# A change to a kernel

A Trainium2 kernel in Tile for eight cores. Each change is traced through the code before it is run; then its result is given, and at the end why.

## The inputs

From the reference program:

~~~python
kernel_name = 'mk_metaformer_d1_conv_nhwc512_r4_e845f2'
~~~

The reference program's inputs, by name, type and shape, before any split over the cores:

~~~text
x: bfloat16 [4, 32, 32, 128]
L0_conv_qkv_w: bfloat16 [384, 128]
L0_conv_qkv_b: bfloat16 [384]
L0_conv_proj_w: bfloat16 [128, 128]
L0_conv_proj_b: bfloat16 [128]
L0_ffn_gate_w: bfloat16 [8, 128]
L0_ffn_gate_b: bfloat16 [8]
L0_ffn_sw1: bfloat16 [2, 512, 128]
L0_ffn_sb1: bfloat16 [2, 512]
L0_ffn_sw2: bfloat16 [2, 128, 512]
L0_ffn_sb2: bfloat16 [2, 128]
L0_ffn_rw1: bfloat16 [8, 512, 128]
L0_ffn_rb1: bfloat16 [8, 512]
L0_ffn_rw2: bfloat16 [8, 128, 512]
L0_ffn_rb2: bfloat16 [8, 128]
~~~

## The kernel

This version passes the check below.

~~~python
import contextlib
import numpy as np
from concourse import mybir
F32 = mybir.dt.float32
BF16 = mybir.dt.bfloat16
ALU = mybir.AluOpType
ACT = mybir.ActivationFunctionType
AX = mybir.AxisListType
def input_shard_spec():
    return {"x": (("core_a", "core_b"), "hbm", None, None)}
def _consts():
    ch = np.arange(128)
    c = ch % 8
    n = np.arange(64)
    i, j = (n % 32) // 4, 2 * (n % 4) + n // 32
    inv = 1.0 / 10000.0 ** (np.arange(0, 4, 2, dtype=np.float32) / 4.0)
    pos = np.where(c[:, None] < 4, i[None, :], j[None, :]).astype(np.float32)
    ang = pos * inv[(c % 4) // 2][:, None].astype(np.float32)
    cos = np.cos(ang)
    sin = np.sin(ang) * np.where(c % 2 == 0, -1.0, 1.0)[:, None]
    p = np.arange(128)
    hmask = ((ch // 8) % 4)[:, None] == np.arange(4)[None, :]
    gmask = (p // 64)[:, None] == np.arange(2)[None, :]
    iota8 = np.broadcast_to(np.arange(8), (128, 8))
    parts = [cos, sin, hmask, gmask, iota8]
    return np.concatenate([np.asarray(a, np.float32) for a in parts], axis=1)
def kernel(tc, ins, outs):
    nc = tc.nc
    x = ins["x"]
    out = outs[0]
    cst_np = _consts()
    NCST = cst_np.shape[1]
    cst_d = nc.inline_tensor(cst_np, name="cst_tab")
    with contextlib.ExitStack() as es:
        pool = es.enter_context(tc.sbuf_pool(name="sb", bufs=1))
        work = es.enter_context(tc.sbuf_pool(name="wk", bufs=2))
        psM = es.enter_context(tc.psum_pool(name="psM", bufs=1))
        NB = {"s": 4, "v": 1, "w": 1, "m": 2}
        def pm(shape, dt=F32, tag="m"):
            return psM.tile(shape, dt, tag=tag, name="ps_" + tag, bufs=NB[tag])
        xs = pool.tile([128, 4, 128], BF16, name="xs")
        nc.scalar.dma_start(out=xs[:].rearrange("p k c -> p (k c)"),
                            in_=x.rearrange("b r (j k) c -> (b r j) (k c)", k=4))
        qkvT = pool.tile([128, 384], BF16, name="qkvT")
        nc.sync.dma_start_transpose(out=qkvT[:].rearrange("p (o r) -> p o r", o=1), in_=ins["L0_conv_qkv_w"][:, :])
        cst = pool.tile([128, NCST], F32, name="cst")
        nc.scalar.dma_start(out=cst[:], in_=cst_d[:, :])
        w1p = pool.tile([128, 10, 512], BF16, name="w1p")
        w1T = pool.tile([128, 10, 512], BF16, name="w1T")
        w2T = pool.tile([128, 4, 10, 128], BF16, name="w2T")
        wpT = pool.tile([128, 128], BF16, name="wpT")
        nc.sync.dma_start_transpose(
            out=w1T[:, 0:2].rearrange("p e f -> p (e f)").rearrange("p (o r) -> p o r", o=1),
            in_=ins["L0_ffn_sw1"][:, :, :].rearrange("e f d -> (e f) d"))
        nc.sync.dma_start_transpose(out=wpT[:].rearrange("p (o r) -> p o r", o=1), in_=ins["L0_conv_proj_w"][:, :])
        for h in range(2):
            nc.sync.dma_start_transpose(
                out=w1T[:, 2 + 4 * h:6 + 4 * h].rearrange("p e f -> p (e f)").rearrange("p (o r) -> p o r", o=1),
                in_=ins["L0_ffn_rw1"][4 * h:4 * h + 4, :, :].rearrange("e f d -> (e f) d"))
        nc.sync.dma_start_transpose(
            out=w2T[:, :, 0:2].rearrange("p c e d -> p c (e d)"),
            in_=ins["L0_ffn_sw2"][:, :, :].rearrange("e d f -> (e d) f"))
        for h in range(2):
            nc.sync.dma_start_transpose(
                out=w2T[:, :, 2 + 4 * h:6 + 4 * h].rearrange("p c e d -> p c (e d)"),
                in_=ins["L0_ffn_rw2"][4 * h:4 * h + 4, :, :].rearrange("e d f -> (e d) f"))
        ident = pool.tile([128, 128], BF16, name="ident")
        nc.gpsimd.memset(ident[:], 0.0)
        mhalf = pool.tile([128, 2], F32, name="mhalf")
        nc.gpsimd.memset(mhalf[:], -0.5)
        bqkv = pool.tile([3, 128], BF16, name="bqkv")
        nc.gpsimd.dma_start(out=bqkv[:], in_=ins["L0_conv_qkv_b"][:].rearrange("(a d) -> a d", a=3))
        nc.gpsimd.affine_select(out=ident[:], in_=ident[:], compare_op=ALU.not_equal, fill=1.0, base=0,
                                pattern=[[-1, 128]], channel_multiplier=1)
        sel3 = pool.tile([3, 128], BF16, name="sel3")
        nc.gpsimd.memset(sel3[:], 0.0)
        nc.gpsimd.affine_select(out=sel3[:], in_=sel3[:], compare_op=ALU.not_equal, fill=1.0, base=-2,
                                pattern=[[0, 128]], channel_multiplier=1)
        va = pool.tile([128, 4, 16, 2, 9], BF16, name="va")
        nc.vector.memset(va[:], 0.0)
        on = [pool.tile([128, 2, 2, 128], BF16, name=f"on{w}") for w in range(2)]
        nc.vector.memset(on[0][:], 0.0)
        for g in range(2):
            nc.vector.memset(va[64 * g:64 * g + 64, :, :, g, 8:9], 1.0)
        ones = pool.tile([2, 128], BF16, name="ones")
        nc.vector.memset(ones[:], 1.0)
        tT = pool.tile([128, 2, 256], BF16, name="tT")
        gw = pool.tile([8, 128], BF16, name="gw")
        gb = pool.tile([8, 1], BF16, name="gb")
        gwp = pool.tile([8, 128], BF16, name="gwp")
        bp = pool.tile([1, 128], BF16, name="bp")
        sb2 = pool.tile([2, 128], BF16, name="sb2")
        rb2 = pool.tile([8, 128], BF16, name="rb2")
        def late_pool_work():
            nc.gpsimd.dma_start(out=bp[:], in_=ins["L0_conv_proj_b"][:].rearrange("(a d) -> a d", a=1))
            nc.gpsimd.memset(on[1][:], 0.0)
            nc.gpsimd.memset(tT[96:128], 1.0)
            nc.gpsimd.dma_start(out=w1p[127:128, 0:2], in_=ins["L0_ffn_sb1"][:, :].rearrange("(o e) f -> o e f", o=1))
            nc.gpsimd.dma_start(out=w1p[127:128, 2:10], in_=ins["L0_ffn_rb1"][:, :].rearrange("(o e) f -> o e f", o=1))
            nc.gpsimd.dma_start(out=gw[:], in_=ins["L0_ffn_gate_w"][:, :])
            nc.gpsimd.dma_start(out=gb[:], in_=ins["L0_ffn_gate_b"][:].rearrange("(a d) -> a d", d=1))
            nc.gpsimd.dma_start(out=sb2[:], in_=ins["L0_ffn_sb2"][:, :])
            nc.gpsimd.dma_start(out=rb2[:], in_=ins["L0_ffn_rb2"][:, :])
            nc.gpsimd.tensor_scalar(out=gwp[:, 0:127], in0=gw[:, 0:127], scalar1=gw[:, 127:128], scalar2=None, op0=ALU.subtract)
            nc.gpsimd.tensor_copy(gwp[:, 127:128], gb[:])
        hmask = cst[:, 128:132]
        iota8 = cst[:, 134:142]
        mt = pool.tile([128, 128], BF16, name="mt")
        istk = pool.tile([128, 64], BF16, name="istk")
        gmask = pool.tile([128, 2, 8], BF16, name="gmask")
        cs = pool.tile([128, 2, 64], BF16, name="cs")
        def late_dve_setup():
            nc.vector.tensor_copy(cs[:], cst[:, 0:128].rearrange("p (a n) -> p a n", a=2))
            nc.vector.tensor_copy(gmask[:], cst[:, 132:134].unsqueeze(2).broadcast_to([128, 2, 8]))
            nc.vector.tensor_tensor(out=istk[:], in0=ident[:, 0:64], in1=ident[:, 64:128], op=ALU.add)
            nc.vector.tensor_scalar(out=mt[:], in0=ident[:], scalar1=ident[:, 127:128], scalar2=None, op0=ALU.subtract)
        qksw = pool.tile([128, 256], BF16, name="qksw")
        a3 = qkvT[:, 0:256].rearrange("p (a t) -> p a t", t=2)
        b3 = qksw[:].rearrange("p (a t) -> p a t", t=2)
        nc.vector.tensor_copy(b3[:, :, 0:1], a3[:, :, 1:2])
        nc.vector.tensor_copy(b3[:, :, 1:2], a3[:, :, 0:1])
        bsw = pool.tile([3, 128], BF16, name="bsw")
        a3 = bqkv[:].rearrange("p (a t) -> p a t", t=2)
        b3 = bsw[:].rearrange("p (a t) -> p a t", t=2)
        nc.vector.tensor_copy(b3[:, :, 0:1], a3[:, :, 1:2])
        nc.vector.tensor_copy(b3[:, :, 1:2], a3[:, :, 0:1])
        pb = pm([128, 64], BF16)
        nc.tensor.transpose(pb[:, 0:3], bqkv[:], ident[0:3, 0:3])
        nc.tensor.transpose(pb[:, 4:7], bsw[:], ident[0:3, 0:3])
        bT = pool.tile([128, 8], F32, name="bT")
        nc.vector.tensor_copy(bT[:, 0:7], pb[:, 0:7])
        def layernorm(src, eps):
            st = work.tile([128, 2, 6], F32, name="st")
            mv = work.tile([128, 2, 2], F32, name="mv")
            for t in range(2):
                nc.vector.bn_stats(out=st[:, t], in_=src[:, t])
            for t in range(2):
                nc.vector.bn_aggr(out=mv[:, t], in_=st[:, t])
            rs = work.tile([128, 2], F32, name="rs")
            ve = work.tile([128, 2], F32, name="ve")
            nc.vector.tensor_scalar(out=ve[:], in0=mv[:, :, 1], scalar1=eps, scalar2=None, op0=ALU.add)
            nc.gpsimd.tensor_tensor(out=rs[:], in0=ve[:], in1=mhalf[:], op=ALU.pow)
            xn = work.tile([128, 2, 128], BF16, name="xn")
            for t in range(2):
                nc.vector.tensor_scalar(out=xn[:, t], in0=src[:, t], scalar1=mv[:, t, 0:1], scalar2=rs[:, t:t + 1],
                                        op0=ALU.subtract, op1=ALU.mult)
            return xn
        xT = pool.tile([128, 4, 128], BF16, name="xT")
        x1 = pool.tile([128, 2, 2, 128], F32, name="x1")
        cw = pool.tile([128, 2, 2, 8], F32, name="cw")
        cwT = pool.tile([8, 2, 2, 128], BF16, name="cwT")
        gwT = pool.tile([128, 8], BF16, name="gwT")
        identg = ident[:].rearrange("p (i g j) -> p g i j", g=4, j=4)
        def ln1(w):
            xn = layernorm(xs[:, w::2], 1e-6)
            pt = pm([128, 4, 2, 32], BF16)
            for t in range(2):
                nc.tensor.matmul(pt[:, :, t].rearrange("c g (i j) -> c g i j", j=4), lhsT=xn[:, t], rhs=identg, is_transpose=True, start=True, stop=True)
            nc.scalar.copy(xT[:, 2 * w:2 * w + 2].rearrange("c t n -> c (t n)"), pt[:].rearrange("c g k n -> c (g k n)"))
        def qkv(w):
            rot = {}
            for qk in (1, 0):
                pr = pm([128, 2, 256])
                rhs = xT[:, 2 * w:2 * w + 2].rearrange("c t n -> c (t n)")
                nc.tensor.matmul(pr[:, 0], lhsT=qkvT[:, 128 * qk:128 * qk + 128], rhs=rhs, start=True, stop=True)
                nc.tensor.matmul(pr[:, 1], lhsT=qksw[:, 128 * qk:128 * qk + 128], rhs=rhs, start=True, stop=True)
                qb = work.tile([128, 2, 4, 64], BF16, name="qb")
                for a in range(2):
                    nc.scalar.activation(out=qb[:, a].rearrange("c t n -> c (t n)"), in_=pr[:, a], func=ACT.Identity,
                                         bias=bT[:, 4 * a + qk:4 * a + qk + 1])
                tt = work.tile([128, 2, 4, 64], BF16, name="tt")
                for a in range(2):
                    nc.vector.tensor_tensor(out=tt[:, a], in0=qb[:, a], in1=cs[:, a].unsqueeze(1).broadcast_to([128, 4, 64]),
                                            op=ALU.mult)
                r = work.tile([128, 4, 64], BF16, name=f"rot{qk}")
                nc.vector.tensor_tensor(out=r[:], in0=tt[:, 0], in1=tt[:, 1], op=ALU.add)
                rot[qk] = r
                if qk == 1:
                    km = work.tile([128, 4, 4, 64], BF16, name="km")
                    for j in range(4):
                        if j < 3:
                            nc.vector.tensor_scalar(out=km[:, j], in0=r[:], scalar1=hmask[:, j:j + 1], scalar2=None, op0=ALU.mult)
                        else:
                            nc.scalar.activation(out=km[:, j], in_=r[:], func=ACT.Copy, scale=hmask[:, j:j + 1])
            pv = pm([128, 2, 128])
            for t in range(2):
                nc.tensor.matmul(pv[:, t], lhsT=xT[:, 2 * w + t], rhs=qkvT[:, 256:384], start=True, stop=False)
                nc.tensor.matmul(pv[:, t], lhsT=sel3[:], rhs=bqkv[:], start=False, stop=True)
            for g in range(2):
                sl = slice(64 * g, 64 * g + 64)
                nc.scalar.copy(va[sl, 2 * w:2 * w + 2, :, g, 0:8], pv[sl].rearrange("p t (h d) -> p t h d", d=8))
            return rot[0], km
        last_exp = [None]
        def st_a(w, b, r, f):
            qr, km = f
            rr = slice(64 * b + 32 * r, 64 * b + 32 * r + 32)
            s1 = pm([128, 2, 4, 64], tag="s")
            for T in range(2):
                for g in range(2):
                    nc.tensor.matmul(s1[64 * g:64 * g + 64, T], lhsT=qr[rr, 2 * T + g], rhs=km[rr, :, 2 * T + g],
                                     start=(T == 0), stop=(T == 1), skip_group_check=True)
            s2 = pm([128, 2, 4, 64], tag="s")
            for T in range(2):
                for j in range(4):
                    for g in range(2):
                        nc.tensor.matmul(s2[64 * g:64 * g + 64, T, j], lhsT=km[rr, j, 2 * T + g], rhs=qr[rr, 2 * T + g],
                                         start=(T == 0 and j == 0), stop=False, skip_group_check=True)
            nm = work.tile([128, 8], BF16, name="nm", bufs=3)
            nc.vector.tensor_reduce(out=nm[:], in_=s1[:].rearrange("p t j m -> p (t j) m"), axis=AX.X, op=ALU.max, negate=True)
            nm2 = work.tile([128, 2, 8], BF16, name="nm2", bufs=3)
            nc.vector.tensor_tensor(out=nm2[:], in0=nm[:].unsqueeze(1).broadcast_to([128, 2, 8]), in1=gmask[:], op=ALU.mult)
            return s2, nm2
        def st_b(s2, nm2):
            for k in range(8):
                for g in range(2):
                    nc.tensor.matmul(s2[64 * g:64 * g + 64, k // 4, k % 4], lhsT=nm2[:, g, k:k + 1].broadcast_to([128, 64]),
                                     rhs=istk[:], start=False, stop=True, skip_group_check=True)
            E = work.tile([128, 2, 4, 64], BF16, name="E", bufs=3)
            last_exp[0] = nc.scalar.activation(out=E[:], in_=s2[:], func=ACT.Exp, scale=float(8.0 ** -0.5))
            return E
        def st_c(w, b, r, E, pav):
            sl = slice(64 * b, 64 * b + 64)
            for T in range(2):
                for j in range(4):
                    hp = 4 * r + j
                    nc.tensor.matmul(pav[sl, T, hp], lhsT=E[:, T, j, :],
                                     rhs=va[:, 2 * w + T, 8 * b + hp].rearrange("p g d -> p (g d)"), start=True, stop=True)
            if r == 1:
                rc = work.tile([128, 32], F32, name="rc")
                nc.vector.reciprocal(out=rc[sl], in_=pav[sl].rearrange("p t h (g d) -> p (t h g) d", d=9)[:, :, 8])
                for T in range(2):
                    pd = pav[sl, T].rearrange("p h (g d) -> p h g d", d=9)
                    nc.vector.tensor_tensor(
                        out=on[w][sl, T, :, 64 * b:64 * b + 64].rearrange("p g (h d) -> p h g d", d=8),
                        in0=pd[:, :, :, 0:8],
                        in1=rc[sl, 16 * T:16 * T + 16].rearrange("p (h g o) -> p h g o", g=2, o=1).broadcast_to([64, 8, 2, 8]),
                        op=ALU.mult)
        def attn_end(w):
            pT = pm([128, 2, 8, 4, 4])
            for T in range(2):
                for g in range(2):
                    for k in range(2):
                        nc.tensor.matmul(pT[:, k, :, 2 * T + g], lhsT=on[w][:, T, g],
                                         rhs=istk[:, 32 * k:32 * k + 32].rearrange("p (i j) -> p i j", j=4), start=True, stop=True)
            aT = work.tile([128, 2, 128], BF16, name="aT")
            nc.scalar.copy(aT[:].rearrange("c k p -> c (k p)"), pT[:].rearrange("c k i g j -> c (k i g j)"))
            pp = pm([128, 2, 128])
            for k in range(2):
                nc.tensor.matmul(pp[:, k], lhsT=aT[:, k], rhs=wpT[:], start=True, stop=False)
                nc.tensor.matmul(pp[:, k], lhsT=ones[0:1, :], rhs=bp[:], start=False, stop=True)
            nc.vector.tensor_tensor(out=x1[:, w], in0=pp[:], in1=xs[:, w::2], op=ALU.add)
            tn = layernorm(x1[:, w], 1e-5)
            pt2 = pm([128, 2, 128], BF16)
            for k in range(2):
                nc.tensor.transpose(pt2[:, k], tn[:, k], ident[:])
            nc.scalar.copy(tT[0:127, w].rearrange("c (t p) -> c t p", t=2), pt2[0:127])
        def gate(w):
            pl = pm([128, 2, 8])
            for dc in range(2):
                nc.tensor.matmul(pl[:, dc], lhsT=tT[:, w, 128 * dc:128 * dc + 128], rhs=gwT[:], start=True, stop=True)
            lg = work.tile([128, 2, 8], F32, name="lg")
            nc.vector.tensor_copy(lg[:], pl[:])
            mx = work.tile([128, 2, 8], F32, name="mx")
            ix = work.tile([128, 2, 8], mybir.dt.uint32, name="ix")
            for dc in range(2):
                nc.vector.max(out=mx[:, dc], in_=lg[:, dc])
            lm = work.tile([128, 2, 8], F32, name="lm")
            nc.vector.tensor_tensor(out=lm[:], in0=lg[:], in1=mx[:, :, 0:1].broadcast_to([128, 2, 8]), op=ALU.subtract)
            th = work.tile([128, 2, 8], F32, name="th")
            nc.scalar.activation(out=th[:], in_=lm[:], func=ACT.Tanh, scale=0.5)
            for dc in range(2):
                nc.vector.max_index(out=ix[:, dc], in_max=mx[:, dc], in_values=lg[:, dc])
            ixf = work.tile([128, 2, 2], F32, name="ixf")
            nc.vector.tensor_copy(ixf[:], ix[:, :, 0:2])
            sel = work.tile([128, 2, 2, 8], F32, name="sel")
            for k in range(2):
                nc.vector.tensor_tensor(out=sel[:, k], in0=iota8.unsqueeze(1).broadcast_to([128, 2, 8]),
                                        in1=ixf[:, :, k:k + 1].broadcast_to([128, 2, 8]), op=ALU.is_equal)
            nc.vector.tensor_tensor(out=sel[:, 0], in0=sel[:, 0], in1=sel[:, 1], op=ALU.add)
            den = work.tile([128, 2, 8], F32, name="den")
            nc.vector.tensor_scalar(out=den[:], in0=th[:], scalar1=-1.0, scalar2=1.0, op0=ALU.mult, op1=ALU.add)
            nc.vector.reciprocal(out=den[:], in_=den[:])
            ex = work.tile([128, 2, 8], F32, name="ex")
            nc.vector.scalar_tensor_tensor(out=ex[:], in0=th[:], scalar=1.0, in1=den[:], op0=ALU.add, op1=ALU.mult)
            sm = work.tile([128, 2], F32, name="sm")
            nc.vector.tensor_reduce(out=sm[:], in_=ex[:], axis=AX.X, op=ALU.add)
            nc.vector.reciprocal(out=sm[:], in_=sm[:])
            nc.vector.tensor_tensor(out=ex[:], in0=ex[:], in1=sel[:, 0], op=ALU.mult)
            nc.vector.tensor_tensor(out=cw[:, w], in0=ex[:], in1=sm[:].unsqueeze(2).broadcast_to([128, 2, 8]), op=ALU.mult)
            cwb = work.tile([128, 2, 8], BF16, name="cwb")
            nc.vector.tensor_copy(cwb[:], cw[:, w])
            pc = pm([128, 2, 128], BF16)
            for dc in range(2):
                nc.tensor.transpose(pc[0:8, dc], cwb[:, dc], ident[:])
            nc.vector.tensor_copy(cwT[:, w], pc[0:8])
        allo = pool.tile([128, 8, 2, 256], BF16, name="allo")
        groups = [list(range(8))]
        def moe(w):
            acc = work.tile([128, 2, 128], F32, name="acc")
            ob = work.tile([128, 2, 128], BF16, name="ob")
            ysh = pm([128, 2, 128], tag="v")
            def g1(e):
                hs = work.tile([128, 4, 256], BF16, name="hs", bufs=3)
                for c2 in range(2):
                    hp = pm([128, 2, 256], tag="s")
                    for c in range(2):
                        cc = 2 * c2 + c
                        nc.tensor.matmul(hp[:, c], lhsT=w1p[:, e, 128 * cc:128 * cc + 128], rhs=tT[:, w], start=True, stop=True)
                    ge = nc.scalar.activation(out=hs[:, 2 * c2:2 * c2 + 2], in_=hp[:], func=ACT.Gelu)
                    if w == 0 and e == 0 and c2 == 0:
                        tc.add_manual_dep(ge.ins, last_exp[0].ins.name,
                                          mybir.DependencyInfo(mybir.DependencyClass.NoSync, mybir.DependencyReason.DATA),
                                          reason="one table switch")
                return hs
            def g2(e, hs):
                y = ysh if e < 2 else pm([128, 2, 128])
                for t in range(2):
                    for c in range(4):
                        nc.tensor.matmul(y[:, t], lhsT=hs[:, c, 128 * t:128 * t + 128], rhs=w2T[:, c, e],
                                         start=(c == 0 and (e >= 2 or (e == 0 and t == 0))), stop=(c == 3 and e != 0),
                                         skip_group_check=True)
                if e == 1:
                    for t in range(2):
                        nc.tensor.matmul(y[:, t], lhsT=ones[0:2, :], rhs=sb2[:], start=False, stop=False, skip_group_check=True)
                        nc.tensor.matmul(y[:, t], lhsT=cwT[:, w, t], rhs=rb2[:], start=False, stop=True, skip_group_check=True)
                    nc.vector.tensor_tensor(out=acc[:], in0=y[:], in1=x1[:, w], op=ALU.add)
                if e >= 2:
                    for t in range(2):
                        dst = ob if e == 9 else acc
                        nc.vector.scalar_tensor_tensor(out=dst[:, t], in0=y[:, t], scalar=cw[:, w, t, e - 2:e - 1],
                                                       in1=acc[:, t], op0=ALU.mult, op1=ALU.add)
            prev = g1(0)
            for e in range(1, 10):
                cur = g1(e)
                g2(e - 1, prev)
                prev = cur
            g2(9, prev)
            return ob
        outv = out.rearrange("b h w c -> (b h w c)").rearrange("(r p k c) -> p r k c", r=8, k=4, c=128)
        def send(w, ob):
            with tc.collective(replica_groups=groups, shared_outs=[allo[:, :, w]], sems=1) as cc:
                (recv,) = cc.sems
                cc.remote_dma_broadcast_einops(allo[:, :, w], ob[:].rearrange("p t c -> p (t c)"), remote_sem=recv,
                                               repeat="R p f -> S p R f")
                cc.wait_inc(recv, 16, acquire=[allo[:, :, w]])
            for k in range(2):
                nc.sync.dma_start(out=outv[:, :, w + 2 * k], in_=allo[:, :, w, 128 * k:128 * k + 128])
        ln1(0)
        late_dve_setup()
        f = [qkv(0), None]
        items = [(w, b, r) for w in range(2) for b in range(2) for r in range(2)]
        pavs = {}
        A, B = {}, {}
        def w1prep(e):
            pw = pm([128, 512], tag="w")
            nc.tensor.matmul(pw[:], lhsT=mt[:], rhs=w1T[:, e], start=True, stop=True)
            nc.scalar.copy(w1p[0:127, e], pw[0:127])
        for step in range(len(items) + 2):
            if step < len(items):
                w, b, r = items[step]
                A[step] = st_a(w, b, r, f[w])
            if step == 0:
                ln1(1)
                late_pool_work()
                f[1] = qkv(1)
            if 1 <= step <= len(items):
                B[step - 1] = st_b(*A.pop(step - 1))
            if step >= 2:
                w, b, r = items[step - 2]
                if (b, r) == (0, 0):
                    pavs[w] = pm([128, 2, 8, 18], tag="v")
                st_c(w, b, r, B.pop(step - 2), pavs[w])
                if (b, r) == (1, 1):
                    attn_end(w)
                    if w == 0:
                        late = pool.tile([1, 1], F32, name="late")
                        late_ins = nc.gpsimd.tensor_copy(late[:], x1[0:1, 0, 0, 0:1]).ins
                        tc.hold_ready_signals(groups, behind=late_ins)
        pg = pm([128, 8], BF16)
        nc.tensor.transpose(pg[:], gwp[:], ident[0:8, 0:8])
        nc.vector.tensor_copy(gwT[:], pg[:])
        for e in range(10):
            w1prep(e)
        gate(0)
        gate(1)
        o0 = moe(0)
        send(0, o0)
        o1 = moe(1)
        send(1, o1)
~~~

## The check

Each version is built for the chip and then run in the instruction-level simulator with its race detector on. The run must end, and the outputs must be finite and agree with the reference within bounds. A version can fail by a data race, a semaphore race, a deadlock, NaN or inf, wrong values, a read of memory that it has not written, or a refusal by the build. The simulator fills memory that was never written with NaN and refuses most reads of bytes that still belong to an earlier tile. Tile gives a tile its slot at its first write; tiles of one tag take their slots in the order in which the code first writes them, while other ready work may be reordered; a deadlock over slots is found when the kernel is built.

## Change 1, to the kernel above

~~~diff
--- before.py
+++ after.py
@@ -6,6 +6,7 @@
 ALU = mybir.AluOpType
 ACT = mybir.ActivationFunctionType
 AX = mybir.AxisListType
+PE, DVE, ACTE = mybir.EngineType.PE, mybir.EngineType.DVE, mybir.EngineType.Activation
 def input_shard_spec():
     return {"x": (("core_a", "core_b"), "hbm", None, None)}
 def _consts():
@@ -22,7 +23,8 @@
     hmask = ((ch // 8) % 4)[:, None] == np.arange(4)[None, :]
     gmask = (p // 64)[:, None] == np.arange(2)[None, :]
     iota8 = np.broadcast_to(np.arange(8), (128, 8))
-    parts = [cos, sin, hmask, gmask, iota8]
+    blk = (ch // 8)[:, None] == np.arange(16)[None, :]
+    parts = [cos, sin, hmask, gmask, iota8, blk]
     return np.concatenate([np.asarray(a, np.float32) for a in parts], axis=1)
 def kernel(tc, ins, outs):
     nc = tc.nc
@@ -109,8 +111,10 @@
         istk = pool.tile([128, 64], BF16, name="istk")
         gmask = pool.tile([128, 2, 8], BF16, name="gmask")
         cs = pool.tile([128, 2, 64], BF16, name="cs")
+        blk = pool.tile([128, 16], BF16, name="blk")
         def late_dve_setup():
             nc.vector.tensor_copy(cs[:], cst[:, 0:128].rearrange("p (a n) -> p a n", a=2))
+            nc.vector.tensor_copy(blk[:], cst[:, 142:158])
             nc.vector.tensor_copy(gmask[:], cst[:, 132:134].unsqueeze(2).broadcast_to([128, 2, 8]))
             nc.vector.tensor_tensor(out=istk[:], in0=ident[:, 0:64], in1=ident[:, 64:128], op=ALU.add)
             nc.vector.tensor_scalar(out=mt[:], in0=ident[:], scalar1=ident[:, 127:128], scalar2=None, op0=ALU.subtract)
@@ -159,6 +163,7 @@
             nc.scalar.copy(xT[:, 2 * w:2 * w + 2].rearrange("c t n -> c (t n)"), pt[:].rearrange("c g k n -> c (g k n)"))
         def qkv(w):
             rot = {}
+            sqs = []
             for qk in (1, 0):
                 pr = pm([128, 2, 256])
                 rhs = xT[:, 2 * w:2 * w + 2].rearrange("c t n -> c (t n)")
@@ -175,6 +180,9 @@
                 r = work.tile([128, 4, 64], BF16, name=f"rot{qk}")
                 nc.vector.tensor_tensor(out=r[:], in0=tt[:, 0], in1=tt[:, 1], op=ALU.add)
                 rot[qk] = r
+                sq = work.tile([128, 256], BF16, name=f"sq{qk}")
+                nc.gpsimd.tensor_tensor(out=sq[:], in0=r[:].rearrange("c t n -> c (t n)"), in1=r[:].rearrange("c t n -> c (t n)"), op=ALU.mult)
+                sqs.append(sq)
                 if qk == 1:
                     km = work.tile([128, 4, 4, 64], BF16, name="km")
                     for j in range(4):
@@ -189,32 +197,46 @@
             for g in range(2):
                 sl = slice(64 * g, 64 * g + 64)
                 nc.scalar.copy(va[sl, 2 * w:2 * w + 2, :, g, 0:8], pv[sl].rearrange("p t (h d) -> p t h d", d=8))
-            return rot[0], km
+            nr = pm([128, 4, 16])
+            for i in range(4):
+                nc.tensor.matmul(nr[:, i], lhsT=sqs[i // 2][:, 128 * (i % 2):128 * (i % 2) + 128], rhs=blk[:], start=True, stop=True)
+            nx = work.tile([128, 1], BF16, name="nx")
+            nc.vector.tensor_reduce(out=nx[:], in_=nr[:].rearrange("p a h -> p (a h)"), axis=AX.X, op=ALU.max)
+            nt = pm([1, 128], BF16)
+            nc.tensor.transpose(nt[:], nx[:], ident[:])
+            ny = work.tile([1, 1], F32, name="ny")
+            nc.vector.tensor_reduce(out=ny[:], in_=nt[:], axis=AX.X, op=ALU.max)
+            fl = pool.tile([1, 1], mybir.dt.int32, name=f"fl{w}")
+            nc.vector.tensor_scalar(out=fl[:], in0=ny[:], scalar1=float(60.0 * 8.0 ** 0.5), scalar2=None, op0=ALU.is_gt)
+            return rot[0], km, fl
         last_exp = [None]
-        def st_a(w, b, r, f):
-            qr, km = f
+        def st_a(w, b, r, f, slow):
+            qr, km, _ = f
             rr = slice(64 * b + 32 * r, 64 * b + 32 * r + 32)
+            s2 = pm([128, 2, 4, 64], tag="s")
+            for T in range(2):
+                for j in range(4):
+                    for g in range(2):
+                        nc.tensor.matmul(s2[64 * g:64 * g + 64, T, j], lhsT=km[rr, j, 2 * T + g], rhs=qr[rr, 2 * T + g],
+                                         start=(T == 0 and j == 0), stop=(not slow and T == 1 and j == 3), skip_group_check=True)
+            if not slow:
+                return s2, None
             s1 = pm([128, 2, 4, 64], tag="s")
             for T in range(2):
                 for g in range(2):
                     nc.tensor.matmul(s1[64 * g:64 * g + 64, T], lhsT=qr[rr, 2 * T + g], rhs=km[rr, :, 2 * T + g],
                                      start=(T == 0), stop=(T == 1), skip_group_check=True)
-            s2 = pm([128, 2, 4, 64], tag="s")
-            for T in range(2):
-                for j in range(4):
-                    for g in range(2):
-                        nc.tensor.matmul(s2[64 * g:64 * g + 64, T, j], lhsT=km[rr, j, 2 * T + g], rhs=qr[rr, 2 * T + g],
-                                         start=(T == 0 and j == 0), stop=False, skip_group_check=True)
-            nm = work.tile([128, 8], BF16, name="nm", bufs=3)
+            nm = work.tile([128, 8], BF16, name="nm", bufs=2)
             nc.vector.tensor_reduce(out=nm[:], in_=s1[:].rearrange("p t j m -> p (t j) m"), axis=AX.X, op=ALU.max, negate=True)
-            nm2 = work.tile([128, 2, 8], BF16, name="nm2", bufs=3)
+            nm2 = work.tile([128, 2, 8], BF16, name="nm2", bufs=2)
             nc.vector.tensor_tensor(out=nm2[:], in0=nm[:].unsqueeze(1).broadcast_to([128, 2, 8]), in1=gmask[:], op=ALU.mult)
             return s2, nm2
         def st_b(s2, nm2):
-            for k in range(8):
-                for g in range(2):
-                    nc.tensor.matmul(s2[64 * g:64 * g + 64, k // 4, k % 4], lhsT=nm2[:, g, k:k + 1].broadcast_to([128, 64]),
-                                     rhs=istk[:], start=False, stop=True, skip_group_check=True)
+            if nm2 is not None:
+                for k in range(8):
+                    for g in range(2):
+                        nc.tensor.matmul(s2[64 * g:64 * g + 64, k // 4, k % 4], lhsT=nm2[:, g, k:k + 1].broadcast_to([128, 64]),
+                                         rhs=istk[:], start=False, stop=True, skip_group_check=True)
             E = work.tile([128, 2, 4, 64], BF16, name="E", bufs=3)
             last_exp[0] = nc.scalar.activation(out=E[:], in_=s2[:], func=ACT.Exp, scale=float(8.0 ** -0.5))
             return E
@@ -355,10 +377,17 @@
             pw = pm([128, 512], tag="w")
             nc.tensor.matmul(pw[:], lhsT=mt[:], rhs=w1T[:, e], start=True, stop=True)
             nc.scalar.copy(w1p[0:127, e], pw[0:127])
+        def softmax_guard(w, f):
+            rv = nc.values_load(f[2][:], engines=[PE, DVE, ACTE], min_val=0, max_val=1)
+            with tc.If(rv != 0, preferred_fallthrough_block=False):
+                pav = pm([128, 2, 8, 18], tag="v")
+                for b in range(2):
+                    for r in range(2):
+                        st_c(w, b, r, st_b(*st_a(w, b, r, f, True)), pav)
         for step in range(len(items) + 2):
             if step < len(items):
                 w, b, r = items[step]
-                A[step] = st_a(w, b, r, f[w])
+                A[step] = st_a(w, b, r, f[w], False)
             if step == 0:
                 ln1(1)
                 late_pool_work()
@@ -371,6 +400,7 @@
                     pavs[w] = pm([128, 2, 8, 18], tag="v")
                 st_c(w, b, r, B.pop(step - 2), pavs[w])
                 if (b, r) == (1, 1):
+                    softmax_guard(w, f[w])
                     attn_end(w)
                     if w == 0:
                         late = pool.tile([1, 1], F32, name="late")
~~~

### Trace

1. Hunks in order, without judgement.
 - Names `PE, DVE, ACTE` for engine types.
 - `_consts`: a sixth part `blk`, [128,16], appended to `cst`.
 - New SBUF tile `blk` BF16, copied from `cst[:, 142:158]` in `late_dve_setup`.
 - `qkv`: `sqs`, tiles `sq1`/`sq0` [128,256] BF16, written on GpSimd from `r`.
 - `qkv` tail: PSUM `nr` [128,4,16] and `nt` [1,128] (tag "m"); SBUF `nx`, `ny`, `fl{w}` int32; the return gains `fl`.
 - `st_a`: `s2` first, then `s1`, `nm`, `nm2` only if `slow`; `nm`/`nm2` bufs 3 to 2.
 - `st_b`: the max-subtraction matmuls only if `nm2 is not None`.
 - `softmax_guard`: `values_load` on three engines, `tc.If`, a second `pav` (tag "v"), and four slow passes.
 - Calls: `st_a(..., False)`; the guard runs before `attn_end(w)`.

2. Are columns 142:158 the block table? Widths: cos 64, sin 64 (128), hmask 4 (132), gmask 2 (134), iota8 8 (142), blk 16 (158). `NCST` comes from the array, so the tile and its DMA both grow to 158. `blk[p, h] = (p//8 == h)` is one column per head of eight channels. `late_dve_setup()` runs before `qkv(0)`, so `blk` has its writer before the first `nr` matmul.

3. Are the new GpSimd squares legal? `sq` and both inputs are SBUF, BF16, 128 partitions, and GpSimd touches no PSUM here. `r` is written by DVE just before, and Tile carries that cross-engine wait. Each `sq` name has two slots and two users, w=0 and w=1, so no slot is reused.

4. Does `nr` hold what the guard needs? `sqs[0]` is k (qk=1 comes first) and `sqs[1]` is q. For i=0..3 the lhsT slices are k[0:128], k[128:256], q[0:128], q[128:256], each contracted over 128 channels with `blk`, giving [128 tokens,16 heads]. Bytes: 4*16*4 = 256, one bank. Each matmul has `start=True` on its own 16 columns; a later start clears bits but not data, as the Trainium skill's PSUM page states, and nothing is accumulated afterwards. All 64 columns are written before the reduce.

5. The scalar chain: `nx` [128,1] is a max into BF16, not an accumulating add. The transpose of `nx` gives [1,128] BF16 in PSUM, the same form as `pc[0:8, dc]` from `cwb` with 8 columns. An even unit-step run of 128 two-byte slots places each element properly. `ny` reads one partition of PSUM; `fl` becomes 0 or 1, within `min_val=0, max_val=1`. Two "m" slots rotate through pr, pr, pv, nr, nt; each is released by a reader that needs no later "m" tile, so no cycle forms.

6. Can dropping the max overflow? The larger norm squared bounds |q·k|. At most 60*sqrt(8) = 169.7 gives a scaled exponent of at most 60. exp(60) is about 1e26, finite in BF16 and FP32, and 64 such terms are far below 3e38. exp(-60) is about 1e-26, still normal, so the reciprocal is finite. BF16 rounding of the squares moves the bound by under a percent, with the FP32 limit near 88. Above the threshold the fast result may be bad, but the slow path rewrites all of `on[w]`'s useful blocks: b=0 and b=1 at r==1, T=0,1.

7. Accumulation flags in the fast `st_a`. For g=0 the first matmul (T=0,j=0) starts and clears partitions 0-63; for g=1, 64-127. The remaining seven slices per half find clear bits and overwrite. `stop` is set only at T=1,j=3, so are the other slices open at the Exp? The passing `s1` reads its T=0 half after `stop=(T == 1)` alone, and `stop` has no hardware effect. The slow pass keeps `stop=False` and lets `st_b` add onto set bits, as before.

8. Slots at the first guard, step 5. Tag "s": `A[5]`'s `s2` holds one of four; each slow pass takes `s2` then `s1`, with `s1` freed by the reduce and `s2` by the Exp. Peak is three, or four if a predecessor lingers. Tag "E": `B[4]` holds one of three, and the guard's E is consumed by its own `st_c`. Tag "v": `pavs[0]` had its last reader in `st_c` at item 3, printed before the guard, so the If's `pav` can take the single slot. `pavs[1]` is first written at step 6, after it. At the second guard, step 9, no A or B remains; `ysh` comes later. No slot held outside the If waits on something after it while the If waits for that slot.

9. Operands alive inside the If: `qr`/`km` of w=0 and w=1 fill two slots each, and no third user appears. `va`, `gmask` and `istk` are written at setup or in `qkv`. Instructions in the body are matmul, vector ops and activation only, which matches PE, DVE and ACTE. `fl0` and `fl1` carry distinct names, as `on0`/`on1` do.

10. Does the conditional write to `on[w]` race with `attn_end`? `st_c` inside the If and `attn_end`'s matmuls both touch `on[w]`, and the tracker sees both; the If is one scheduling unit between them. With the branch not taken, the fast `on[w]` remains.

11. A suspicious side effect: `st_b` in the guard reassigns `last_exp[0]`, so after step 9 it names an Exp inside the second If. `add_manual_dep(ge.ins, last_exp[0].ins.name, ...)` then draws a NoSync edge from an outer Gelu to an instruction in the If's body. Its direction is sound, since the guard is traced before `moe(0)`, and it can make no cycle. Both instructions sit on ScalarE, and ordinary data edges such as `on[w]` already cross the same boundary. How a manual name edge is resolved there is not printed; the Trainium skill does not say.

12. SBUF growth: sq 2 KiB, blk 32 B, `cst` 64 B, scalars small; against large spare space, nothing tight. PSUM remains 4+1+1+2 = 8 banks.

13. Weighing: no certain fault appears. The riskiest new access is the If's reuse of tag "v" and `on[w]`, closed by `st_c`'s last read of `pavs[w]` standing before `softmax_guard(w, f[w])` and by `attn_end(w)` after it. The remaining doubt is the manual edge into the If body, which would fail at build. The forecast is a pass.

Verdict before the run: it passes the check (chance of passing: 66 in 100).

### Result

The version deadlocked.

~~~text
concourse.bass_interp.DeadlockException: Deadlock detected!
Tile ps_s_491 (needed by I-489, BassTileConditionalBlock from kernel.py::382) is waiting for a slot of tag 's' of pool 'psM' (bufs=4); only 1 of that tag's slots is held (by ps_s_446), but this control-flow block can't start until as many are free as its body uses.
If the tiles on a line above must be live at the same time, raise bufs= for their tag or give some of them another tag.
Core 0, ins I-708, InstMatmult from kernel.py::265 deadlocked waiting for instruction I-597, InstTensorTensor from kernel.py::255 to complete in instruction I-708
Core 0, ins I-708, InstMatmult from kernel.py::265 deadlocked waiting for instruction I-705, InstTensorTensor from kernel.py::255 to complete in instruction I-708
Core 0, ins I-709, InstMatmult from kernel.py::265 deadlocked waiting for instruction I-708, InstMatmult from kernel.py::265 to start in instruction I-709
Core 0, ins I-710, InstMatmult from kernel.py::265 deadlocked waiting for instruction I-708, InstMatmult from kernel.py::265 to start in instruction I-710
Core 0, ins I-711, InstMatmult from kernel.py::265 deadlocked waiting for instruction I-597, InstTensorTens
~~~

## Trying a fix

The message says that the block of line 382, the `tc.If` in `softmax_guard`, cannot start: its body must find all its tag "s" slots free, and `ps_s_446` holds one of four. The four slow passes write eight "s" tiles, so they use all four. At step 5, `A[5]`'s `s2`, likely `ps_s_446`, was written before the guard. Its Exp comes at step 6 and its `E` must follow the guard's `E` tiles, so neither can go first. `B[4]` likewise keeps one of three `E` slots. The matmul of line 265 in `attn_end` only waits behind the block; the message is cut there. The added call `softmax_guard(w, f[w])` sets it off. A repair must run the guard with no score tile pending. PSUM's eight banks are taken, so draining the pipeline first is preferable to more buffers.

~~~diff
--- before.py
+++ after.py
@@ -400,11 +400,11 @@
                     pavs[w] = pm([128, 2, 8, 18], tag="v")
                 st_c(w, b, r, B.pop(step - 2), pavs[w])
-                if (b, r) == (1, 1):
-                    softmax_guard(w, f[w])
-                    attn_end(w)
-                    if w == 0:
-                        late = pool.tile([1, 1], F32, name="late")
-                        late_ins = nc.gpsimd.tensor_copy(late[:], x1[0:1, 0, 0, 0:1]).ins
-                        tc.hold_ready_signals(groups, behind=late_ins)
+        for w in range(2):
+            softmax_guard(w, f[w])
+            attn_end(w)
+            if w == 0:
+                late = pool.tile([1, 1], F32, name="late")
+                late_ins = nc.gpsimd.tensor_copy(late[:], x1[0:1, 0, 0, 0:1]).ins
+                tc.hold_ready_signals(groups, behind=late_ins)
         pg = pm([128, 8], BF16)
         nc.tensor.transpose(pg[:], gwp[:], ident[0:8, 0:8])
~~~

After the loop every `s2`, `E` and `pavs[w]` has had its last reader traced, so both blocks can find four "s", three `E`, two `rc` and one "v" slot free. `attn_end(0)` between them takes none of those tags, and `on[0]` and `on[1]` are separate tiles. No memory is added. The remaining risk is `last_exp[0]`, which names an Exp inside the second block for the Gelu's manual edge, and any fault in the branch that the deadlock hid. Chance of passing: 77 in 100.

The patched version passed the check.

The run confirms that the deadlock is gone and hid no other failure that this check meets; nothing printed shows whether either If was taken, so the values of the slow passes may be untested. The patched version was not run on a chip. It cures the fault for the check: both blocks stay, and no fast score or `E` tile is held at either. "A repair must run the guard with no score tile pending" is too strong: by the same rule, separate tags for the slow score tiles and the slow `E` tiles, with the four "s" banks divided, would also free the block. Given up is the overlap of the first guard and `attn_end(0)` with the second half's attention.

## Why change 1 failed

The deciding rule comes from the message: a control-flow block starts only when each tag has as many free slots as its whole body uses for tiles first written in it. The check adds that tiles of one tag are first written in code order. Before the change no block stood in the loop, so each "s" tile waited for one slot only, and item 5's Exp could go ahead without any later tile.

On a chip. The build stops while the instructions are being ordered, so no program exists and nothing reaches a chip.

The trace in hindsight. Step 8 went wrong: "Peak is three, or four if a predecessor lingers" and "No slot held outside the If waits on something after it". It counted tiles live at once, as if the body could recycle slots of a partly occupied tag, although step 10 itself calls the If one scheduling unit.

The step listed `A[5]` and `B[4]` as holders but never asked what releases them. For `B[4]` the answer is `st_c` in step 6, which first writes `pavs[1]`, behind the guard's `pav` of tag "v"; by the same rule this likely closes a second cycle, which the message does not list and no run tested alone. The step's account of the second guard, with no A or B left, holds, and the patched version puts both guards in that position.

Step 11's doubt about the manual edge is not what the message reports, and the patched version passes while it still sets `last_exp[0]` inside the If. Step 13's "no certain fault appears" rests on step 8 and falls with it.

To carry over. When an If is put into a software pipeline, count for each tag it shares with outside code the slots its whole body uses for tiles first written in it, and list the tiles held across that point. Where the two together exceed the tag's slots, check that enough of the held tiles can be released without a result of the block and without a tile that is first written after it and has a tag the body also uses.
